# A change to a kernel

A Trainium2 kernel in raw Bass. Each change is traced through the code before it is run; then its result is given, and at the end why.

## The inputs

From the reference program:

~~~python
kernel_name = 'mk_flamingo_gated_d1_seqx_r4_173a1c'
~~~

The reference program's inputs, by name, type and shape:

~~~text
x: float32 [2, 1024, 256]
ctx_1024: float32 [2, 154, 256]
mask_BxS2_bf1: bool [2, 154]
g_xattn: float32 [1]
g_ffn: float32 [1]
L0_xattn_Wq: float32 [256, 256]
L0_xattn_bq: float32 [256]
L0_xattn_Wk: float32 [256, 256]
L0_xattn_bk: float32 [256]
L0_xattn_Wv: float32 [256, 256]
L0_xattn_bv: float32 [256]
L0_xattn_Wo: float32 [256, 256]
L0_xattn_bo: float32 [256]
L0_ffn_Wg: float32 [256, 8]
L0_ffn_W1: float32 [8, 256, 1024]
L0_ffn_b1: float32 [8, 1024]
L0_ffn_W2: float32 [8, 1024, 256]
L0_ffn_b2: float32 [8, 256]
~~~

## The kernel

This version passes the check below. Parts that the changes do not touch are left out, as marked.

~~~python
from contextlib import ExitStack
import concourse.bass as bass
import numpy as np
from concourse import mybir
P = 128
F32, F16, I32, U8 = mybir.dt.float32, mybir.dt.float16, mybir.dt.int32, mybir.dt.uint8
ALU = mybir.AluOpType
ACT = mybir.ActivationFunctionType
AX_X = mybir.AxisListType.X
N_HEADS = 16
TOP_K = 2
EPS = 1e-5
RSQRT_MAGIC = 0x5F3759DF
MASKED = -10000.0
TILES_PER_UNIT = 2
def build(nc, x, ctx, mask, g_xattn, g_ffn, wq, bq, wk, bk, wv, bv, wo, bo, wg, w1, b1, w2, b2, out):
    B, L, D = x.shape
    S = ctx.shape[1]
    E = wg.shape[1]
    F = w1.shape[2]
    N = B * L
    T = N // P
    HD = D // N_HEADS
    KC = D // P
    NPAIR = N_HEADS // 2
    UT = TILES_PER_UNIT * P
    U = N // UT
    UNITS_PER_BATCH = L // UT
    S2 = S - P
    SP = P + 32
    FC = F // P
    NT = (N * TOP_K + E * (P - 1)) // P
    TAB = NT + 2
    W_CHUNK = 1024
    W_SCALE = 64.0
    PLACES = 8
    LOOP = (NT - 5) // 2
    assert NT % 2 == 1
    assert D == 256 and HD == 16 and 0 < S2 <= 32 and E == 8
    ROW_ONE = 96
    ROW_MAX = 97
    ROWS = ROW_MAX + N_HEADS
    SCORE_SCALE = 1.0 / float(np.sqrt(HD))
    MASK_ADDEND = MASKED / SCORE_SCALE
    x_t = x.rearrange("b l d -> (b l) d").rearrange("(t p) d -> p t d", p=P)
    out_t = out[0:N, :].rearrange("(t p) d -> p t d", p=P)
    xn2_dram = nc.dram_tensor("xn2_scratch", [N, D], F32).ap()
    xn2_t = xn2_dram.rearrange("(t p) d -> p t d", p=P)
    es = ExitStack()
    with es:
        def sb(name, shape, dt=F32):
            return es.enter_context(nc.sbuf_tensor(name, shape, dt))
        def sem(name):
            return es.enter_context(nc.semaphore(name))
        X = sb("X", [P, T, D])
# ... lines 56 to 61 left out
        Z = sb("Z", [P, T, E])
# ... lines 63 to 66 left out
        with ExitStack() as es_setup:
# ... lines 68 to 71 left out
            WT_kv = sb("WT_kv", [P, 2, KC, D])
            ctxT = sb("ctxT", [P, KC, B, SP])
            ctxT_late = sb("ctxT_late", [P, KC, B, 4, SP - P])
            b1_nat = sb("b1_nat", [E * FC, P])
            bias_k, bias_v, bias_v_pad = sb("bias_k", [P, KC]), sb("bias_v", [P, D]), sb("bias_v_pad", [P, D])
# ... lines 77 to 83 left out
        with ExitStack() as es_attn:
            outer, es = es, es_attn
            WT_qo = sb("WT_qo", [P, 2, KC, D])
            kst = sb("kst", [P, B, NPAIR, 2, SP], F16)
            kst_late = sb("kst_late", [P, B, NPAIR, 2 * (SP - P)], F16)
            v_a = sb("v_a", [P, B, N_HEADS, HD + 1])
            v_b = sb("v_b", [P, B, 4, 4, HD + 1])
# ... lines 91 to 107 left out
            before = sb("before", [P, P], F16)
# ... lines 109 to 139 left out
        bank = [es.enter_context(nc.psum_tensor(f"bank{i}", [P, 512], F32)) for i in range(8)]
        XT_BANKS, Y_BANKS, H_BANKS = bank[4:6], bank[6:8], (bank[0:2], bank[2:4])
        INIT_BANKS = (bank[0], bank[1], bank[3], bank[6])
        S2_BANKS, PV_BANKS, A_BANK, Q_BANK, S1_BANKS = bank[0:2], bank[2:4], bank[4], bank[5], bank[6:8]
        x_loaded = [sem(f"x_loaded{u}") for u in range(U)]
        ctx_loaded, w_loaded, bias_loaded = sem("ctx_loaded"), sem("w_loaded"), sem("bias_loaded")
        zeroed, consts_made, select_made = sem("zeroed"), sem("consts_made"), sem("select_made")
        mask_row_made, tanh_made = sem("mask_row_made"), sem("tanh_made")
        setup_filled, setup_evac_act, setup_evac_dve = sem("setup_filled"), sem("setup_evac_act"), sem("setup_evac_dve")
        kv_filled, kv_made, kst_landed, kst_mid_landed, mask_made = sem("kv_filled"), sem("kv_made"), sem("kst_landed"), sem("kst_mid_landed"), sem("mask_made")
        v_made, ctx_late_made, kst_late_made = sem("v_made"), sem("ctx_late_made"), sem("kst_late_made")
        bo_gated = sem("bo_gated")
        dve_step = sem("dve_step")
        ln1_done, x_biased = sem("ln1_done"), sem("x_biased")
        a_filled, a_evac, q_filled, q_high, q_free = sem("a_filled"), sem("a_evac"), sem("q_filled"), sem("q_high"), sem("q_free")
        qst_landed = [sem(f"qst_landed{i}") for i in range(3)]
        max_landed = [sem(f"max_landed{i}") for i in range(3)]
        s1_filled, rowmax_done, negmax_done = sem("s1_filled"), sem("rowmax_done"), sem("negmax_done")
        s2_filled, exp_done, pv_done, attn_normed = sem("s2_filled"), sem("exp_done"), sem("pv_done"), sem("attn_normed")
        x2_done, ln2_done = sem("x2_done"), sem("ln2_done")
        xn2_stored = sem("xn2_stored")
        consts2_made = sem("consts2_made")
        w_staged, w_used, w_ready = [sem("w_staged0"), sem("w_staged1")], sem("w_used"), sem("w_ready")
        w_high = sem("w_high")
        exp_z_made, chosen_made, comb_made = sem("exp_z_made"), sem("chosen_made"), sem("comb_made")
        ranked, combT_filled, combT_made = sem("ranked"), sem("combT_filled"), sem("combT_made")
        at_place_made, tab_filled, tables_made = sem("at_place_made"), sem("tab_filled"), sem("tables_made")
        init_filled, init_added, init_stored = sem("init_filled"), sem("init_added"), sem("init_stored")
        cols_made, gather_issued, scatter_issued = sem("cols_made"), sem("gather_issued"), sem("scatter_issued")
        gathered = [sem("gathered0"), sem("gathered1")]
        xt_filled, xh_made, xl_made = sem("xt_filled"), sem("xh_made"), sem("xl_made")
        h_filled, gelu_done, hh_made, hl_made = sem("h_filled"), sem("gelu_done"), sem("hh_made"), sem("hl_made")
        y_filled, y_half_made, y_made, scattered = sem("y_filled"), sem("y_half_made"), sem("y_made"), sem("scattered")
        ITEMS = NPAIR + 2
        MAX_ITEMS = 3
        FRAMES = range(-2, U + 1)
        def live(u):
            return 0 <= u < U
        A_USES = [(k, u + d) for u in FRAMES for k, d in (("xT", 2), ("attnT", -1), ("maxT", 1), ("xn2T", -1)) if live(u + d)]
        Q_USES = [(k, u + d) for u in FRAMES for k, d in (("q", 2), ("wo", -1), ("logits", -1)) if live(u + d)]
        a_nth = {use: n + 1 for n, use in enumerate(A_USES)}
        q_nth = {use: n + 1 for n, use in enumerate(Q_USES)}
        QST_PER_USE, MAX_PER_USE = 12 * 16, 2 * 16
        KST_LANDED, KST_MID_LANDED = 16 * 8 * 2 * KC, 16 * 8 * KC
        def item_heads(i):
            return ("pair", i if i < 4 else i - 1) if i % 5 != 4 else ("late", i // 5)
        chunks = [(w1[e, k * P:(k + 1) * P, :], W1H, W1L, (e * KC + k) * F) for e in range(E) for k in range(KC)]
        chunks += [(w2[e, k * P:(k + 4) * P, :].rearrange("(c p) d -> p c d", p=P), W2[:, 0, :], W2[:, 1, :], (e * FC + k) * D)
                   for e in range(E) for k in range(0, FC, 4)]
        W_SLOTS = {u: tuple(range(2 * (u + 3), ITEMS)) if u < 0 else (1, 2, 3, 4, 6, 7) for u in FRAMES}
        w_steps = [(u, i) for u in FRAMES for i in W_SLOTS[u]]
        assert len(w_steps) >= 2 * len(chunks)
        first_chunk = {u + 2: w_steps.index((u, W_SLOTS[u][0])) // 2 for u in FRAMES if live(u + 2)}
        bias_at = {n: u for u, n in first_chunk.items()}
        def stack_keys(engine, grp, src, c, landed):
            for r in range(8):
                row = 32 * grp + 16 * (r % 2)
                engine.dma_start(kst[row:row + 16, :, 4 * c + r // 2, r % 2, 0:S],
                                 src[16 * r:16 * r + 16, c, :].rearrange("p (b s) -> p b s", b=B)).then_inc(landed, 16)
        block = es.enter_context(nc.Block())
        @block.sync
        def _(sp):
            sp.dma_start(ctx_a[:, :, :], ctx[:, 0:P, :].rearrange("b s d -> s b d")).then_inc(ctx_loaded, 16)
            sp.dma_start(ctx_b[:, :, :], ctx[:, P:S, :].rearrange("b s d -> s b d")).then_inc(ctx_loaded, 16)
            for u in range(2):
                sp.dma_start(X[:, 2 * u:2 * u + 2, :], x_t[:, 2 * u:2 * u + 2, :]).then_inc(x_loaded[u], 16)
            for n, w in enumerate((wq, wk, wv, wo)):
                sp.dma_start(W_nat[:, n, :, :], w.rearrange("(c p) d -> p c d", p=P)).then_inc(w_loaded, 16)
            for u in range(2, U):
                sp.dma_start(X[:, 2 * u:2 * u + 2, :], x_t[:, 2 * u:2 * u + 2, :]).then_inc(x_loaded[u], 16)
            sp.wait_ge(zeroed, 2)
            for c in range(KC):
                for grp, src in ((0, kh), (2, kl)):
                    sp.wait_ge(kv_made, 2 * c + grp // 2 + 1)
                    stack_keys(sp, grp, src, c, kst_landed)
            for u in FRAMES:
                if live(u + 2):
                    v = u + 2
                    if v >= 3:
                        sp.wait_ge(s2_filled, ITEMS * (v - 2))
                    sp.wait_ge(q_high, v + 1)
                    for grp in (0, 2):
                        for r in range(4):
                            sp.dma_start(qst[v % 3][32 * grp:32 * grp + 32, r:NPAIR:4, :],
                                         qh[32 * r:32 * r + 32, :, :]).then_inc(qst_landed[v % 3], 16)
                    sp.wait_ge(q_free, q_nth["q", v])
                    for r in range(4):
                        sp.dma_start(qst[v % 3][32:64, r:NPAIR:4, :],
                                     ql[32 * r:32 * r + 32, :, :]).then_inc(qst_landed[v % 3], 16)
                if live(u + 1):
# ... lines 230 to 236 left out
                    v = u - 1
                    sp.wait_ge(ln2_done, v + 1)
                    sp.dma_start(xn2_t[:, 2 * v:2 * v + 2, :], xn2[:, :, :]).then_inc(xn2_stored, 16)
            for q in range(4):
                sp.wait_ge(init_added, 2 * q + 2)
                sp.dma_start(out_t[:, 4 * q:4 * q + 4, :], X[:, 4 * q:4 * q + 4, :]).then_inc(init_stored, 16)
            sp.dma_start(out[N:N + P, :], X[:, 0, :]).then_inc(init_stored, 16)
            sp.wait_ge(init_stored, 16 * 5)
        @block.gpsimd
        def _(pool):
            nc.gpsimd.memset(kst[:, 0, :, :, :], 0.0).then_inc(zeroed, 1)
            nc.gpsimd.memset(kst[:, 1, :, :, :], 0.0).then_inc(zeroed, 1)
            nc.gpsimd.memset(ident[:, :], 0.0).then_inc(zeroed, 1)
            nc.gpsimd.memset(pad_mask[:, :], 1.0).then_inc(zeroed, 1)
            pool.wait_ge(zeroed, 4)
            nc.gpsimd.affine_select(out=ident[:, :], in_=ident[:, :], compare_op=ALU.not_equal, fill=1.0, base=0,
                                    pattern=[[-1, P]], channel_multiplier=1).then_inc(consts_made, 1)
            for j in range(4):
                pool.wait_ge(consts_made, j + 1)
                part = pad_mask[32 * j:32 * j + 32, :]
                nc.gpsimd.affine_select(out=part, in_=part, compare_op=ALU.is_ge, fill=0.0, base=S2 - 1,
                                        pattern=[[0, 1]], channel_multiplier=-1).then_inc(consts_made, 1)
            pool.wait_ge(consts_made, 5)
            for b in range(B):
                if b:
                    pool.wait_ge(select_made, b)
                sel = kst[ROW_ONE:ROW_ONE + 32, b, :, :, 0:S].rearrange("p n a s -> p (n a) s")
                nc.gpsimd.affine_select(out=sel, in_=sel, compare_op=ALU.not_equal, fill=1.0, base=-1,
                                        pattern=[[-1, N_HEADS], [0, S]], channel_multiplier=1).then_inc(select_made, 1)
            def load(n):
                src = chunks[n][0]
                dst = W_stage[n % 2][:, :]
                if len(src.shape) == 3:
                    dst = dst.rearrange("p (c d) -> p c d", c=4)
                pool.dma_start(dst, src).then_inc(w_staged[n % 2], 16)
            load(0)
            load(1)
            for c in range(KC):
                pool.wait_ge(kv_made, 2 * c + 1)
                stack_keys(pool, 1, kh, c, kst_mid_landed)
            pool.wait_ge(bo_gated, 1)
            for n, (_, high, low, at) in enumerate(chunks):
                stage = W_stage[n % 2]
                if n in bias_at:
                    u = bias_at[n]
                    pool.wait_ge(ln1_done, u + 1)
                    nc.gpsimd.tensor_tensor(X[:, 2 * u:2 * u + 2, :], X[:, 2 * u:2 * u + 2, :],
                                            bias_o[:, :].unsqueeze(1).broadcast_to([P, 2, D]), ALU.add).then_inc(x_biased, 1)
                pool.wait_ge(w_high, n + 1)
                if n == E * KC:
                    pool.wait_ge(kst_late_made, 1)
                nc.gpsimd.tensor_tensor(low[:, at:at + W_CHUNK], stage[:, :], high[:, at:at + W_CHUNK], ALU.subtract).then_inc(w_ready, 1)
                if n + 2 < len(chunks):
                    pool.wait_ge(w_ready, n + 1)
                    load(n + 2)
            pool.wait_ge(q_free, len(Q_USES))
            pool.wait_ge(xn2_stored, 16 * U)
            nc.gpsimd.memset(ones[:, :], 1.0).then_inc(consts2_made, 1)
            nc.gpsimd.memset(before[:, :], 1.0).then_inc(consts2_made, 1)
            nc.gpsimd.memset(lower[:, :, :], 1.0).then_inc(consts2_made, 1)
            pool.wait_ge(consts2_made, 3)
            nc.gpsimd.affine_select(out=before[:, :], in_=before[:, :], compare_op=ALU.is_gt, fill=0.0, base=0,
                                    pattern=[[1, P]], channel_multiplier=-1).then_inc(consts2_made, 1)
            nc.gpsimd.affine_select(out=lower[:, :, :], in_=lower[:, :, :], compare_op=ALU.is_gt, fill=0.0, base=0,
                                    pattern=[[1, E], [-1, E]], channel_multiplier=0).then_inc(consts2_made, 1)
            exact = dict(allow_small_or_imprecise_dtypes=True)
            nc.gpsimd.iota(iota_slot[:, :], pattern=[[1, P]], base=0, channel_multiplier=0, **exact).then_inc(consts2_made, 1)
            nc.gpsimd.iota(iota_tile[:, :], pattern=[[1, TAB]], base=0, channel_multiplier=0, **exact).then_inc(consts2_made, 1)
            nc.gpsimd.iota(token_no[:, :], pattern=[[0, TOP_K], [P, T]], base=1, channel_multiplier=1, **exact).then_inc(consts2_made, 1)
            nc.gpsimd.iota(spare_row[:, :], pattern=[[0, 1]], base=N + 1, channel_multiplier=1, **exact).then_inc(consts2_made, 1)
            def gather(t, par):
                pool.wait_ge(cols_made, t + 1)
                pool.sem_inc(gather_issued, 1)
                nc.gpsimd.indirect_dma_start(out=xg[par][:, :], out_offset=None, in_=xn2_dram,
                                             in_offset=bass.IndirectOffsetOnAxis(ap=gather_col[par][:, 0:1], axis=0)
                                             ).then_inc(gathered[par], 16)
            def scatter(t, par, first=False):
                pool.wait_ge(y_made, t + 1)
                if not first:
                    pool.wait_ge(scattered, 16 * t)
                pool.sem_inc(scatter_issued, 1)
                nc.gpsimd.indirect_dma_start(out=out, out_offset=bass.IndirectOffsetOnAxis(ap=scatter_col[par][:, 0:1], axis=0),
                                             in_=y_sb[par][:, :], in_offset=None, compute_op=ALU.add).then_inc(scattered, 16)
            gather(0, 0)
            gather(1, 1)
            for t in range(2, 5):
                pool.wait_ge(xt_filled, t - 1)
                gather(t, t % 2)
            pool.wait_ge(init_stored, 16 * 5)
            def two_tiles(t, first=False):
                for d in range(2):
                    pool.wait_ge(xt_filled, t + (d + 3))
                    gather(t + (d + 4), 1 - d)
                    scatter(t + (d - 1), d, first=first and d == 0)
            two_tiles(1, first=True)
            with pool.Fori(0, LOOP) as pair:
                two_tiles(pair * 2 + 3)
            for t in range(NT - 3, NT):
                scatter(t, t % 2)
            pool.wait_ge(scattered, 16 * NT)
            for par in range(2):
                pool.wait_ge(gathered[par], 16 * ((TAB + 1 - par) // 2))
        BIAS_DMAS = 10
        @block.scalar
        def _(act):
# ... lines 342 to 354 left out
            for n in (0, 2, 4, 6):
                act.wait_ge(setup_filled, n + 1)
                if n == 0:
                    ins = nc.scalar.activation(ctxT[:, :, 0, 0:S], bank[0][:, 0:KC * SP].rearrange("p (c s) -> p c s", c=KC)[:, :, 0:S], ACT.Copy)
                elif n == 6:
                    ins = nc.scalar.activation(b1T[:, :], bank[6][:, 0:E * FC], ACT.Copy)
                else:
                    ins = nc.scalar.activation({2: WT_kv[:, 0, :, :], 4: WT_qo[:, 0, :, :]}[n].rearrange("p c d -> p (c d)"), bank[n][:, :], ACT.Copy)
                ins.then_inc(setup_evac_act, 1)
            act.wait_ge(select_made, 2)
            act.wait_ge(mask_made, 1)
            for b in range(B):
                nc.scalar.activation(kst[ROW_ONE:ROW_ONE + 1, b, :, :, 0:S].rearrange("p n a s -> p (n a) s"),
                                     mask_f[ROW_ONE:ROW_ONE + 1, b * S:(b + 1) * S].unsqueeze(1).broadcast_to([1, N_HEADS, S]),
                                     ACT.Copy, scale=-MASK_ADDEND, bias=MASK_ADDEND).then_inc(mask_row_made, 1)
            def weights_high(n, part):
                _, high, _, at = chunks[n]
                stage = W_stage[n % 2]
                if part == 0:
                    act.wait_ge(w_staged[n % 2], 16 * (n // 2 + 1))
                    nc.scalar.activation(high[:, at:at + W_CHUNK], stage[:, :], ACT.Copy, scale=W_SCALE)
                else:
                    nc.scalar.activation(stage[:, :], stage[:, :], ACT.Copy, scale=W_SCALE).then_inc(w_high, 1)
            for u in FRAMES:
                for i in range(ITEMS):
                    if live(u):
                        g = ITEMS * u + i
                        act.wait_ge(s2_filled, g + 1)
                        if g >= 3:
                            act.wait_ge(pv_done, g - 2)
                        nc.scalar.activation(probs[:, g % 3, :, :].rearrange("p a t -> p (a t)"), S2_BANKS[g % 2][:, :],
                                             ACT.Exp, scale=SCORE_SCALE).then_inc(exp_done, 1)
                    if i == 0 and live(u + 2):
                        v = u + 2
                        act.wait_ge(a_filled, a_nth["xT", v])
                        if v >= 1:
                            act.wait_ge(q_filled, q_nth["q", v - 1])
                        nc.scalar.activation(xnT[:, :, :].rearrange("p c t -> p (c t)"), A_BANK[:, :], ACT.Copy).then_inc(a_evac, 1)
                    if i == 2 and live(u - 1):
                        v = u - 1
                        act.wait_ge(a_filled, a_nth["attnT", v])
                        if v >= 1:
                            act.wait_ge(q_filled, q_nth["wo", v - 1])
                        nc.scalar.activation(attnT[:, :, :, :].rearrange("p j c t -> p (j c t)"), A_BANK[:, :], ACT.Copy).then_inc(a_evac, 1)
                    if i == 1 and live(u + 2):
                        v = u + 2
                        act.wait_ge(q_filled, q_nth["q", v])
# ... lines 402 to 405 left out
                        ins.then_inc(q_high, 1)
                    if i == 6 and live(u + 1):
                        v = u + 1
                        act.wait_ge(a_filled, a_nth["maxT", v])
                        if v >= 1:
                            act.wait_ge(max_landed[(v - 1) % 3], MAX_PER_USE * ((v - 1) // 3 + 1))
                        nc.scalar.activation(negmaxT[:, :], A_BANK[0:2 * N_HEADS, 0:P], ACT.Copy).then_inc(a_evac, 1)
                    if i in W_SLOTS[u]:
                        n, part = divmod(w_steps.index((u, i)), 2)
                        if n < len(chunks):
                            weights_high(n, part)
                    if i == 8 and live(u - 1):
                        v = u - 1
                        act.wait_ge(a_filled, a_nth["xn2T", v])
# ... lines 420 to 428 left out
            def to_high(t, par):
                act.wait_ge(xt_filled, t + 1)
                nc.scalar.activation(xh[par][:, :], XT_BANKS[par][:, 0:KC * P], ACT.Copy).then_inc(xh_made, 1)
            def gelu(t, par, warm=True):
                column = act.value_load(bias_col[0:1, bass.ds(t, 1)], min_val=0, max_val=(E - 1) * FC)
                if warm:
                    act.wait_ge(hl_made, 2 * t - 2)
                for half in range(2):
                    act.wait_ge(h_filled, 2 * t + half + 1)
                    for m in range(FC // 2 * half, FC // 2 * (half + 1)):
                        ins = nc.scalar.activation(h32[par][:, m * P:(m + 1) * P], H_BANKS[par][half][:, m % 4 * P:(m % 4 + 1) * P],
                                                   ACT.Gelu_apprx_tanh, scale=1.0 / W_SCALE, bias=b1T[:, bass.ds(column + m, 1)])
                    ins.then_inc(gelu_done, 1)
# ... lines 442 to 447 left out
            def two_tiles(t):
                to_high(t + 2, 1)
                gelu(t + 1, 0)
                to_high(t + 3, 0)
                gelu(t + 2, 1)
# ... lines 453 to 457 left out
        def _(dve):
            steps = [0]
            def step(ins):
                steps[0] += 1
                ins.then_inc(dve_step, 1)
                dve.wait_ge(dve_step, steps[0])
            for i in range(3):
                nc.vector.memset(qst[i][ROW_ONE:ROW_ONE + 1, :, :], 1.0)
            nc.vector.memset(ctxT[:, :, :, S:SP], 0.0)
            nc.vector.memset(v_a[:, :, :, :], 1.0)
            step(nc.vector.memset(v_b[:, :, :, :, :], 0.0))
# ... lines 469 to 472 left out
            dve.wait_ge(bias_loaded, 16 * BIAS_DMAS)
            nc.vector.tensor_copy(mask_f[:, :], mask_u8[:, :]).then_inc(mask_made, 1)
            nc.vector.tensor_scalar(bias_v_pad[:, :], bias_v[:, :], pad_mask[:, 0:1], None, ALU.mult)
            dve.wait_ge(tanh_made, 1)
            nc.vector.tensor_scalar(bias_o[:, :], bias_o[:, :], tanh_g[:, 0:1], None, ALU.mult).then_inc(bo_gated, 1)
            for n in (1, 3, 5):
                dve.wait_ge(setup_filled, n + 1)
                if n == 1:
                    ins = nc.vector.tensor_copy(ctxT[:, :, 1, 0:S], bank[1][:, 0:KC * SP].rearrange("p (c s) -> p c s", c=KC)[:, :, 0:S])
                else:
                    ins = nc.vector.tensor_copy({3: WT_kv[:, 1, :, :], 5: WT_qo[:, 1, :, :]}[n].rearrange("p c d -> p (c d)"), bank[n][:, :])
                ins.then_inc(setup_evac_dve, 1)
            dve.wait_ge(setup_evac_act, 1)
            dve.wait_ge(setup_evac_dve, 1)
            nc.vector.tensor_copy(ctxT_late[:, :, :, :, :].rearrange("p k b j s -> p (k b) j s"),
                                  ctxT[:, :, :, P:SP].rearrange("p k b s -> p (k b) s").unsqueeze(2).broadcast_to([P, KC * B, 4, SP - P])
                                  ).then_inc(ctx_late_made, 1)
            dve.wait_ge(mask_made, 1)
            for c in range(KC):
                dve.wait_ge(kv_filled, c + 1)
                step(nc.vector.scalar_tensor_tensor(out=kf[:, c, :], in0=bank[c][:, 0:B * S], scalar=bias_k[:, c:c + 1],
                                                    in1=mask_f[:, :], op0=ALU.add, op1=ALU.mult))
                nc.vector.tensor_copy(kh[:, c, :], kf[:, c, :]).then_inc(kv_made, 1)
                dve.wait_ge(kv_made, 2 * c + 1)
                nc.vector.tensor_tensor(kl[:, c, :], kf[:, c, :], kh[:, c, :], ALU.subtract).then_inc(kv_made, 1)
            dve.wait_ge(kv_filled, 3)
            nc.vector.tensor_tensor(v_a[:, :, :, 0:HD], bank[2][:, :].rearrange("p (b h d) -> p b h d", b=B, h=N_HEADS),
                                    bias_v[:, :].rearrange("p (h d) -> p h d", h=N_HEADS).unsqueeze(1).broadcast_to([P, B, N_HEADS, HD]),
                                    ALU.add).then_inc(v_made, 1)
            dve.wait_ge(kv_filled, 4)
            for b in range(B):
                for j in range(4):
                    rows = slice(32 * j, 32 * j + 32)
                    ins = nc.vector.scalar_tensor_tensor(
                        out=v_b[rows, b, :, j, 0:HD],
                        in0=bank[3][rows, b * D:(b + 1) * D].rearrange("p (q j d) -> p q j d", q=4, j=4)[:, :, j, :],
                        scalar=pad_mask[rows, 0:1],
                        in1=bias_v_pad[rows, :].rearrange("p (q j d) -> p q j d", q=4, j=4)[:, :, j, :],
                        op0=ALU.mult, op1=ALU.add)
            ins.then_inc(v_made, 1)
            dve.wait_ge(kst_landed, KST_LANDED)
            dve.wait_ge(kst_mid_landed, KST_MID_LANDED)
            dve.wait_ge(mask_row_made, B)
            nc.vector.tensor_copy(kst_late[:, :, :, :].rearrange("p b n (a s) -> p (b n a) s", a=2),
                                  kst[:, :, :, :, P:SP].rearrange("p b n a s -> p (b n a) s")).then_inc(kst_late_made, 1)
            def row_stats(src, n, stats, mv, var, rstd, newton, half_bits):
                for j in range(n):
                    ins = nc.vector.bn_stats(stats[:, j, :], src[:, j, :])
                step(ins)
                for j in range(n):
                    ins = nc.vector.bn_aggr(mv[:, j, :], stats[:, j, :])
                step(ins)
                step(nc.vector.tensor_scalar(var[:, :], mv[:, :, 1], EPS, None, ALU.add))
                step(nc.vector.tensor_scalar(half_bits[:, :], var[:, :].bitcast(I32), 1, None, ALU.logical_shift_right))
                nc.vector.tensor_scalar(var[:, :], var[:, :], -0.5, None, ALU.mult)
                step(nc.vector.tensor_scalar(rstd[:, :].bitcast(I32), half_bits[:, :], -1, RSQRT_MAGIC, ALU.mult, ALU.add))
                for _ in range(3):
                    step(nc.vector.tensor_tensor(newton[:, :], rstd[:, :], rstd[:, :], ALU.mult))
                    step(nc.vector.tensor_tensor(newton[:, :], newton[:, :], var[:, :], ALU.mult))
                    step(nc.vector.scalar_tensor_tensor(out=rstd[:, :], in0=newton[:, :], scalar=1.5, in1=rstd[:, :], op0=ALU.add, op1=ALU.mult))
            def normalise(dst, src, mv, rstd):
                for j in range(2):
                    ins = nc.vector.tensor_scalar(dst[:, j, :], src[:, j, :], mv[:, j, 0:1], rstd[:, j:j + 1], ALU.subtract, ALU.mult)
                return ins
            def layernorm1(v):
                if v >= 1:
                    dve.wait_ge(a_filled, a_nth["xT", v - 1])
                normalise(xn, X[:, 2 * v:2 * v + 2, :], mv1[:, 2 * v:2 * v + 2, :], rstd1[:, 2 * v:2 * v + 2]).then_inc(ln1_done, 1)
            for u in range(U):
                dve.wait_ge(x_loaded[u], 16)
            row_stats(X, T, stats1, mv1, var1, rstd1, newton1, half_bits1)
            layernorm1(0)
            for u in FRAMES:
                for i in range(ITEMS):
                    if i == 0 and live(u - 1):
                        v = u - 1
                        dve.wait_ge(pv_done, ITEMS * (v + 1))
                        if v >= 1:
                            dve.wait_ge(a_filled, a_nth["attnT", v - 1])
                        pv = [PV_BANKS[j][:, 0:N_HEADS * (HD + 1)].rearrange("p (h d) -> p h d", h=N_HEADS) for j in range(2)]
                        for j in range(2):
                            ins = nc.vector.reciprocal(recip[:, j, :].unsqueeze(2), pv[j][:, :, HD:HD + 1])
                        step(ins)
                        for j in range(2):
                            nc.vector.tensor_tensor(attn[:, j, :].rearrange("p (h d) -> p h d", h=N_HEADS), pv[j][:, :, 0:HD],
                                                    recip[:, j, :].unsqueeze(2).broadcast_to([P, N_HEADS, HD]),
                                                    ALU.mult).then_inc(attn_normed, 1)
                    if live(u + 1):
                        for n in range(MAX_ITEMS * i, min(MAX_ITEMS * (i + 1), 2 * NPAIR)):
                            g = 2 * NPAIR * (u + 1) + n
                            dve.wait_ge(s1_filled, g + 1)
                            nc.vector.reduce_max(rowmax[:, 2 * n:2 * n + 2],
                                                 S1_BANKS[g % 2][:, 0:2 * S].rearrange("p (a s) -> p a s", a=2),
                                                 AX_X).then_inc(rowmax_done, 1)
                    if i == 2 and live(u + 2):
                        v = u + 2
                        dve.wait_ge(q_high, v + 1)
                        if v >= 1:
                            dve.wait_ge(qst_landed[(v - 1) % 3], QST_PER_USE * ((v - 1) // 3 + 1))
                        for c in range(KC):
                            ins = nc.vector.scalar_tensor_tensor(out=ql[:, c, :], in0=Q_BANK[:, c * UT:(c + 1) * UT], scalar=bias_q[:, c:c + 1],
                                                                 in1=qh[:, c, :], op0=ALU.add, op1=ALU.subtract)
                        ins.then_inc(q_free, 1)
                    if i == 4 and live(u - 1):
                        v = u - 1
                        dve.wait_ge(q_filled, q_nth["wo", v])
                        dve.wait_ge(x_biased, v + 1)
                        unit = X[:, 2 * v:2 * v + 2, :].rearrange("p j d -> p (j d)")
                        nc.vector.scalar_tensor_tensor(out=unit, in0=Q_BANK[:, :], scalar=tanh_g[:, 0:1], in1=unit,
                                                       op0=ALU.mult, op1=ALU.add).then_inc(q_free, 1)
                    if i == 5 and live(u + 1):
                        v = u + 1
                        dve.wait_ge(rowmax_done, 2 * NPAIR * (v + 1))
                        if v >= 1:
                            dve.wait_ge(a_filled, a_nth["maxT", v - 1])
                        nc.vector.tensor_scalar(negmax[:, :], rowmax[:, :], -1.0, None, ALU.mult).then_inc(negmax_done, 1)
                    if i == 5 and live(u - 1):
                        v = u - 1
                        dve.wait_ge(q_free, q_nth["wo", v])
                        if v >= 1:
                            dve.wait_ge(xn2_stored, 16 * v)
                            dve.wait_ge(a_filled, a_nth["xn2T", v - 1])
                        unit = X[:, 2 * v:2 * v + 2, :]
                        row_stats(unit, 2, stats, mv, var, rstd, newton, half_bits)
                        normalise(xn2, unit, mv, rstd).then_inc(ln2_done, 1)
                    if i == 7 and live(u + 3):
                        layernorm1(u + 3)
                    if i == 9 and live(u - 1):
                        v = u - 1
                        dve.wait_ge(q_filled, q_nth["logits", v])
                        nc.vector.tensor_copy(Z[:, 2 * v:2 * v + 2, :].rearrange("p j e -> p (j e)"), Q_BANK[:, 0:2 * E]).then_inc(q_free, 1)
            dve.wait_ge(exp_z_made, 1)
            step(nc.vector.tensor_scalar(exp_z[:, :, :], exp_z[:, :, :], 1.0, None, ALU.add))
            step(nc.vector.reciprocal(sig[:, :, :], exp_z[:, :, :]))
            mine = sig[:, :, :].unsqueeze(3).broadcast_to([P, T, E, E])
            other = sig[:, :, :].unsqueeze(2).broadcast_to([P, T, E, E])
            nc.vector.tensor_tensor(ahead[:, :, :, :], other, mine, ALU.is_gt)
            step(nc.vector.tensor_tensor(tie[:, :, :, :], other, mine, ALU.is_equal))
            dve.wait_ge(consts2_made, 9)
            flat = "p t a b -> p t (a b)"
            step(nc.vector.tensor_tensor(tie[:, :, :, :].rearrange(flat), tie[:, :, :, :].rearrange(flat),
                                         lower[:, :, :].rearrange("p a b -> p (a b)").unsqueeze(1).broadcast_to([P, T, E * E]), ALU.mult))
            step(nc.vector.tensor_tensor(ahead[:, :, :, :].rearrange(flat), ahead[:, :, :, :].rearrange(flat), tie[:, :, :, :].rearrange(flat), ALU.add))
            step(nc.vector.reduce_sum(rank[:, :], ahead[:, :, :, :].rearrange("p t a b -> p (t a) b"), AX_X))
            nc.vector.tensor_scalar(chosen16[:, :], rank[:, :], float(TOP_K), None, ALU.is_lt).then_inc(chosen_made, 1)
            for k in range(TOP_K):
                nc.vector.tensor_scalar(chosen[:, k, :], rank[:, :], float(k), None, ALU.is_equal)
            dve.wait_ge(chosen_made, 1)
            nc.vector.tensor_tensor(combine[:, :, :].rearrange("p t e -> p (t e)"), sig[:, :, :].rearrange("p t e -> p (t e)"),
                                    chosen16[:, :], ALU.mult).then_inc(comb_made, 1)
            dve.wait_ge(ranked, 2)
            nc.vector.memset(no_add[:, :], 0.0)
            step(nc.vector.tensor_scalar(n_int[:, :], bank[1][:, 0:E], float(P - 1), None, ALU.add))
            step(nc.vector.tensor_scalar(n_int[:, :], n_int[:, :], 7, None, ALU.logical_shift_right))
            step(nc.vector.tensor_copy(n_tiles[:, :], n_int[:, :]))
            step(nc.vector.tensor_tensor_scan(out=tile_end[:, :], data0=n_tiles[:, :], data1=no_add[:, :], initial=0.0, op0=ALU.add, op1=ALU.add))
            step(nc.vector.tensor_tensor(tile_base[:, :], tile_end[:, :], n_tiles[:, :], ALU.subtract))
            step(nc.vector.tensor_scalar(tile_base[:, :], tile_base[:, :], float(P), None, ALU.mult))
            step(nc.vector.tensor_tensor(slot_e[:, :].rearrange("p (t e) -> p t e", e=E), bank[0][:, 0:T * E].rearrange("p (t e) -> p t e", e=E),
                                         tile_base[:, :].unsqueeze(1).broadcast_to([P, T, E]), ALU.add))
            for src, dst in ((slot_e[:, :], slot), (sig[:, :, :].rearrange("p t e -> p (t e)"), gate)):
                step(nc.vector.tensor_tensor(picked[:, :, :], chosen[:, :, :], src.unsqueeze(1).broadcast_to([P, TOP_K, T * E]), ALU.mult))
                step(nc.vector.reduce_sum(dst[:, :], picked[:, :, :].rearrange("p k (t e) -> p (k t) e", e=E), AX_X))
            step(nc.vector.tensor_copy(slot_i[:, :], slot[:, :]))
            nc.vector.tensor_scalar(tile_i[:, :], slot_i[:, :], 7, None, ALU.logical_shift_right)
            step(nc.vector.tensor_scalar(place_i[:, :], slot_i[:, :], P - 1, None, ALU.bitwise_and))
            nc.vector.tensor_copy(tile_f[:, :], tile_i[:, :])
            step(nc.vector.tensor_copy(place_f[:, :], place_i[:, :]))
            M = TOP_K * T
# ... lines 642 to 660 left out
            def cols(t, par, warm=True):
                if warm:
                    dve.wait_ge(scattered, 16 * (t - 1))
                nc.vector.tensor_copy(scatter_col[par][:, :], scatter_tab[:, bass.ds(t, 1)])
            def gather_cols(t, par, wait):
                if wait is not None:
                    dve.wait_ge(gathered[par], wait)
                nc.vector.tensor_copy(gather_col[par][:, :], gather_tab[:, bass.ds(t, 1)]).then_inc(cols_made, 1)
            def to_low(t, par):
                dve.wait_ge(xh_made, t + 1)
                nc.vector.tensor_tensor(xl[par][:, :], XT_BANKS[par][:, 0:KC * P], xh[par][:, :], ALU.subtract).then_inc(xl_made, 1)
            def split_h(t, par, half, warm=True):
                cut = slice(FC // 2 * P * half, FC // 2 * P * (half + 1))
                dve.wait_ge(gelu_done, 2 * t + half + 1)
                if warm and half == 0:
                    dve.wait_ge(y_filled, t - 1)
                nc.vector.tensor_copy(hh[par][:, cut], h32[par][:, cut]).then_inc(hh_made, 1)
                dve.wait_ge(hh_made, 2 * t + half + 1)
                nc.vector.tensor_tensor(hl[par][:, cut], h32[par][:, cut], hh[par][:, cut], ALU.subtract).then_inc(hl_made, 1)
            def weigh_y(t, par, warm=True):
                dve.wait_ge(y_filled, t + 1)
                cols(t, par, warm)
                gate = gate_tab[:, bass.ds(t, 1)]
                nc.vector.tensor_scalar(y_sb[par][:, :], Y_BANKS[par][:, 0:D], gate, None, ALU.mult).then_inc(y_half_made, 1)
                dve.wait_ge(y_half_made, t + 1)
                nc.vector.scalar_tensor_tensor(out=y_sb[par][:, :], in0=Y_BANKS[par][:, D:2 * D], scalar=gate, in1=y_sb[par][:, :],
                                               op0=ALU.mult, op1=ALU.add).then_inc(y_made, 1)
# ... lines 688 to 704 left out
            def iteration(t, par, wait, warm=True):
                weigh_y(t - 1, 1 - par, warm=warm)
                gather_cols(t + 4, par, wait)
                split_h(t, par, 1)
                to_low(t + 2, par)
                split_h(t + 1, 1 - par, 0)
            def two_tiles(t, first=False):
                iteration(t, 1, 8 * (t + 1) + 16, warm=not first)
                iteration(t + 1, 0, 8 * (t + 1) + 32, warm=not first)
# ... lines 714 to 723 left out
        def _(pe):
            pe.wait_ge(consts_made, 1)
            pe.wait_ge(ctx_loaded, 32)
            for b in range(B):
                for c in range(KC):
                    nc.tensor.transpose(bank[b][:, c * SP:c * SP + P], ctx_a[:, b, c * P:(c + 1) * P], ident[:, :])
                    ins = nc.tensor.transpose(bank[b][:, c * SP + P:c * SP + S], ctx_b[:, b, c * P:(c + 1) * P], ident[0:S2, 0:S2])
                ins.then_inc(setup_filled, 1)
            pe.wait_ge(w_loaded, 64)
# ... lines 733 to 756 left out
            def a_use(kind, v):
                n = a_nth[kind, v]
                if n >= 2:
                    pe.wait_ge(a_evac, n - 1)
            def q_use(kind, v):
                n = q_nth[kind, v]
                if n >= 2:
                    pe.wait_ge(q_free, n - 1)
            def softmax_v(g):
                u, i = divmod(g, ITEMS)
                kind, n = item_heads(i)
                b = u // UNITS_PER_BATCH
                pe.wait_ge(exp_done, g + 1)
                if i == 0:
                    if u >= 1:
                        pe.wait_ge(attn_normed, 2 * u)
                    else:
                        pe.wait_ge(v_made, 2)
                for j in range(2):
                    for a in range(2):
                        lhs = probs[:, g % 3, a, j * P:(j + 1) * P]
                        if kind == "pair":
                            h = 2 * n + a
                            dst, rhs = PV_BANKS[j][:, h * (HD + 1):(h + 1) * (HD + 1)], v_a[:, b, h, :]
                        else:
                            q = 2 * n + a
                            dst, rhs = PV_BANKS[j][:, 4 * q * (HD + 1):4 * (q + 1) * (HD + 1)], v_b[:, b, q, :, :].rearrange("p j d -> p (j d)")
                        ins = nc.tensor.matmul(dst, lhs, rhs, start=(i == 0 and a == 0), stop=(kind == "late"), skip_group_check=True)
                ins.then_inc(pv_done, 1)
            def max_scores(v, n):
# ... lines 787 to 789 left out
                if n == 0:
                    pe.wait_ge(qst_landed[v % 3], QST_PER_USE * (v // 3 + 1))
                    if v == 0:
                        pe.wait_ge(kst_landed, KST_LANDED)
                        pe.wait_ge(kst_mid_landed, KST_MID_LANDED)
                        pe.wait_ge(mask_row_made, B)
                if g >= 2:
                    pe.wait_ge(rowmax_done, g - 1)
                nc.tensor.matmul(S1_BANKS[g % 2][:, 0:2 * S].rearrange("p (a s) -> p a s", a=2), qst[v % 3][0:ROW_MAX, p, j * P:(j + 1) * P],
                                 kst[0:ROW_MAX, b, p, :, 0:S], start=True, stop=True).then_inc(s1_filled, 1)
            for u in FRAMES:
                for i in range(ITEMS):
                    if i == 0 and live(u - 1):
                        softmax_v(ITEMS * u - 1)
                    if live(u):
                        g = ITEMS * u + i
                        b = u // UNITS_PER_BATCH
                        kind, n = item_heads(i)
# ... lines 808 to 811 left out
                        if g == 4:
                            pe.wait_ge(kst_late_made, 1)
                        dst = S2_BANKS[g % 2]
                        if kind == "pair":
                            for a in range(2):
                                ins = nc.tensor.matmul(dst[:, a * UT:(a + 1) * UT], kst[0:ROWS, b, n, a, 0:P], qst[u % 3][0:ROWS, n, :],
                                                       start=True, stop=True)
                        else:
                            for p in range(4 * n, 4 * n + 4):
                                half, q = p % 2, (p // 2) % 2
                                ins = nc.tensor.matmul(dst[64 * half:64 * half + 64, q * UT:(q + 1) * UT], kst_late[0:ROWS, b, p, :],
                                                       qst[u % 3][0:ROWS, p, :], start=True, stop=True)
                        ins.then_inc(s2_filled, 1)
                    n = MAX_ITEMS * i
                    if live(u + 1):
                        for m in range(n, min(n + 2, 2 * NPAIR)):
                            max_scores(u + 1, m)
                    if i >= 1 and live(u):
                        softmax_v(ITEMS * u + i - 1)
                    if live(u + 1):
                        for m in range(n + 2, min(n + MAX_ITEMS, 2 * NPAIR)):
                            max_scores(u + 1, m)
                    if i == 0 and live(u + 2):
                        v = u + 2
                        a_use("xT", v)
# ... lines 837 to 840 left out
                        ins.then_inc(a_filled, 1)
                    if i == 1 and live(u + 2):
                        v = u + 2
                        q_use("q", v)
# ... lines 845 to 848 left out
                        ins.then_inc(q_filled, 1)
                    if i == 2 and live(u - 1):
                        v = u - 1
                        a_use("attnT", v)
# ... lines 853 to 856 left out
                        ins.then_inc(a_filled, 1)
                    if i == 3 and live(u - 1):
                        v = u - 1
                        q_use("wo", v)
# ... lines 861 to 864 left out
                        ins.then_inc(q_filled, 1)
                    if i == 6 and live(u + 1):
                        v = u + 1
                        a_use("maxT", v)
                        pe.wait_ge(negmax_done, v + 1)
                        nc.tensor.transpose(A_BANK[0:2 * N_HEADS, 0:P], negmax[:, :], ident[:, :]).then_inc(a_filled, 1)
                    if i == 8 and live(u - 1):
                        v = u - 1
                        a_use("xn2T", v)
# ... lines 874 to 877 left out
                        ins.then_inc(a_filled, 1)
                    if i == 9 and live(u - 1):
                        v = u - 1
                        q_use("logits", v)
# ... lines 882 to 913 left out
            def turn(t, par, nth, warm=True):
                pe.wait_ge(gathered[par], nth)
                if warm:
                    pe.wait_ge(xl_made, t - 1)
                for c in range(KC):
                    ins = nc.tensor.transpose(XT_BANKS[par][:, c * P:(c + 1) * P], xg[par][:, c * P:(c + 1) * P], ident[:, :])
                ins.then_inc(xt_filled, 1)
            def weights_of(t):
                return pe.value_load(weight_col[0:1, bass.ds(t, 1)], min_val=0, max_val=(E - 1) * KC * F)
            def layer1(t, par, m, base, warm=True):
                half = m // (FC // 2)
                if warm and m % (FC // 2) == 0:
                    pe.wait_ge(gelu_done, 2 * t + half - 3)
                dst = H_BANKS[par][half][:, m % 4 * P:(m % 4 + 1) * P]
# ... lines 928 to 936 left out
            def layer2(t, par, m, base, warm=True):
                if warm and m == 0:
                    pe.wait_ge(y_made, t - 1)
                if m % (FC // 2) == 0:
                    pe.wait_ge(hl_made, 2 * t + m // (FC // 2) + 1)
                cut = slice(m * P, (m + 1) * P)
                both = W2[:, :, bass.ds(base + m * D, D)]
                nc.tensor.matmul(Y_BANKS[par][:, :].rearrange("p (v d) -> p v d", v=2), hh[par][:, cut], both,
                                 start=(m == 0), stop=(m == FC - 1), skip_group_check=True)
                ins = nc.tensor.matmul(Y_BANKS[par][:, 0:D], hl[par][:, cut], both[:, 0, :], start=False, stop=(m == FC - 1), skip_group_check=True)
                if m == FC - 1:
                    ins.then_inc(y_filled, 1)
            def both_layers(t, par, base, next_base, warm1=True, warm2=True):
                pe.wait_ge(xl_made, t + 2)
                for m in range(FC):
                    layer1(t + 1, 1 - par, m, next_base, warm=warm1)
                    layer2(t, par, m, base, warm=warm2)
# ... lines 954 to 964 left out
            def two_tiles(t, base, first=False):
                turn(t + 2, 1, 8 * (t + 1) + 16)
                next_base = weights_of(t + 1)
                both_layers(t, 1, base, next_base, warm2=not first)
                turn(t + 3, 0, 8 * (t + 1) + 32)
                last_base = weights_of(t + 2)
                both_layers(t + 1, 0, next_base, last_base)
                pe.reg_mov(weights_carried, last_base)
# ... lines 973 to 979 left out
_INS = ["x", "ctx_1024", "mask_BxS2_bf1", "g_xattn", "g_ffn", "L0_xattn_Wq", "L0_xattn_bq", "L0_xattn_Wk", "L0_xattn_bk",
        "L0_xattn_Wv", "L0_xattn_bv", "L0_xattn_Wo", "L0_xattn_bo", "L0_ffn_Wg", "L0_ffn_W1", "L0_ffn_b1", "L0_ffn_W2", "L0_ffn_b2"]
def kernel(**inputs):
# ... lines 983 to 988 left out
    for name in _INS:
# ... lines 990 to 993 left out
        args.append(nc.dram_tensor(f"in_{name}", a.shape, _mybir.dt.from_np(a.dtype), kind="ExternalInput").ap())
    B, L, D = inputs["x"].shape
    args.append(nc.dram_tensor("out_rows", (B * L + P, D), _mybir.dt.float32, kind="ExternalOutput").ap())
# ... lines 997 to 1000 left out
~~~

## The check

Each version is built for the chip and then run in the instruction-level simulator with its race detector on. The run must end, and the outputs must be finite and agree with the reference within bounds. A version can fail by a data race, a semaphore race, a deadlock, NaN or inf, wrong values, a read of memory that it has not written, or a refusal by the build. The simulator fills memory that was never written with NaN and refuses most reads of bytes that still belong to an earlier tile.

## Change 1, to the kernel above

~~~diff
--- before.py
+++ after.py
@@ -186,7 +186,7 @@
         chunks = [(w1[e, k * P:(k + 1) * P, :], W1H, W1L, (e * KC + k) * F) for e in range(E) for k in range(KC)]
         chunks += [(w2[e, k * P:(k + 4) * P, :].rearrange("(c p) d -> p c d", p=P), W2[:, 0, :], W2[:, 1, :], (e * FC + k) * D)
                    for e in range(E) for k in range(0, FC, 4)]
-        W_SLOTS = {u: tuple(range(2 * (u + 3), ITEMS)) if u < 0 else (1, 2, 3, 4, 6, 7) for u in FRAMES}
+        W_SLOTS = {u: tuple(range(2 * (u + 3), ITEMS)) if u < 0 else (1, 2, 4, 5, 7, 8) for u in FRAMES}
         w_steps = [(u, i) for u in FRAMES for i in W_SLOTS[u]]
         assert len(w_steps) >= 2 * len(chunks)
         first_chunk = {u + 2: w_steps.index((u, W_SLOTS[u][0])) // 2 for u in FRAMES if live(u + 2)}
@@ -510,11 +510,6 @@
                         in1=bias_v_pad[rows, :].rearrange("p (q j d) -> p q j d", q=4, j=4)[:, :, j, :],
                         op0=ALU.mult, op1=ALU.add)
             ins.then_inc(v_made, 1)
-            dve.wait_ge(kst_landed, KST_LANDED)
-            dve.wait_ge(kst_mid_landed, KST_MID_LANDED)
-            dve.wait_ge(mask_row_made, B)
-            nc.vector.tensor_copy(kst_late[:, :, :, :].rearrange("p b n (a s) -> p (b n a) s", a=2),
-                                  kst[:, :, :, :, P:SP].rearrange("p b n a s -> p (b n a) s")).then_inc(kst_late_made, 1)
             def row_stats(src, n, stats, mv, var, rstd, newton, half_bits):
                 for j in range(n):
                     ins = nc.vector.bn_stats(stats[:, j, :], src[:, j, :])
@@ -597,6 +592,12 @@
                         normalise(xn2, unit, mv, rstd).then_inc(ln2_done, 1)
                     if i == 7 and live(u + 3):
                         layernorm1(u + 3)
+                    if i == 9 and u == FRAMES[0]:
+                        dve.wait_ge(kst_landed, KST_LANDED)
+                        dve.wait_ge(kst_mid_landed, KST_MID_LANDED)
+                        dve.wait_ge(mask_row_made, B)
+                        nc.vector.tensor_copy(kst_late[:, :, :, :].rearrange("p b n (a s) -> p (b n a) s", a=2),
+                                              kst[:, :, :, :, P:SP].rearrange("p b n a s -> p (b n a) s")).then_inc(kst_late_made, 1)
                     if i == 9 and live(u - 1):
                         v = u - 1
                         dve.wait_ge(q_filled, q_nth["logits", v])
~~~

### Trace

**Step 1. The hunks.**
- Hunk 1: for `u >= 0`, `W_SLOTS[u]` goes from (1,2,3,4,6,7) to (1,2,4,5,7,8). It touches the ScalarE position of `weights_high` (`W_stage`, `W1H`, `W2`, `w_staged`, `w_high`), `w_steps`, `first_chunk` and `bias_at`.
- Hunk 2: removes from the VectorE setup the `kst` to `kst_late` copy, its increment of `kst_late_made`, and the waits on `kst_landed`, `kst_mid_landed`, `mask_row_made`.
- Hunk 3: inserts the same three waits and copy at `i == 9`, `u == FRAMES[0]` = -2.

**Step 2. Do the tables change?**
ITEMS = 10. Frame -2 has `range(2,10)`, 8 steps. Frame -1 has `range(4,10)`, 6 steps. Later frames still have 6 each. The output store covers 4×4 tiles, so T = 16, U = 8, and the total is 8 + 6 + 9×6 = 68 before and after. `b1_nat` is `[E*FC, P]` and `dst` in `layer1` uses 2×4 blocks, which fits FC = 8: 16 + 16 = 32 chunks, 64 steps needed, and the assert holds. First indices are 0, 8, 14, 20, ..., so `first_chunk` = {0:0, 1:4, 2:7, 3:10, 4:13, 5:16, 6:19, 7:22}, unchanged. Every frame starts on an even step, so frame u ≥ 0 carries chunks 7+3u, 8+3u, 9+3u, now at items (1,2), (4,5), (7,8). Frame 8 starts at step 62: chunk 31 is at items 1 and 2, the rest are skipped by `n < len(chunks)`. The 32 increments of `w_high` remain.

**Step 3. Do the new slots close a wait cycle?**
Part 0 of chunk n waits on `w_staged[n % 2]`, which needs `load(n)`. GpSimd issues that in trip n-2, after `w_high >= n-1`, and after `ln1_done >= u+1` when n-2 or an earlier chunk is in `bias_at`.
- Chunk 9+3u (part 0 now at item 7, formerly 6) needs GpSimd trip 7+3u, which waits on `ln1_done >= u+3`. That is `layernorm1(u+2)`, issued by VectorE at frame u-1, item 7. It lies a frame earlier.
- Chunk 8+3u needs trip 6+3u and chunk 7+3u needs trip 5+3u: their `w_high` counts come from earlier ScalarE positions.

In the other direction, VectorE at frame u, item 4 waits on `x_biased >= u` (v = u-1). The bias add of unit v sits at the head of trip `first_chunk[v]`, needing `w_high >= first_chunk[v]`. For v = 0 nothing; for v = 3 (frame 4) chunk 9, finished at frame 0, item 8; for v = 7 (frame 8) chunk 21, finished at frame 4, item 8. All lie frames ahead of the wait, so no cycle forms.

**Step 4. Do the ScalarE neighbours change dangerously?**
Part 0 reads `stage` and writes `high` with no increment; part 1 scales `stage` in place and increments `w_high`. The Trainium skill page "PSUM — Partial Sum Buffer" states that the ScalarE queue is strict FIFO, so part 1 follows part 0. The pair is one item apart in every new slot, as (1,2), (3,4), (6,7) were; in frame 8 and negative frames nothing moved. Between part 0 at item 7 and part 1 at item 8 lies one exp on `probs`. After part 1 at item 8 comes the `xn2T` evacuation, whose buffers in the printed lines are not the stage. This is a read followed by a write on one engine, with no new read-after-write. `w_staged` waits stay at `16 * (n // 2 + 1)`, and `load(n + 2)` is still gated by `w_ready >= n+1`, so only one DMA per stage semaphore is in flight.

**Step 5. Can the moved copy's waits be met?**
- `kst_landed` = 16·8·2·2 = 512: SP issues 32 DMAs after `zeroed >= 2` and `kv_made`, before its frame loop.
- `kst_mid_landed` = 256: GpSimd issues 16 DMAs before the chunk loop.
- `mask_row_made` = B: ScalarE, before its frame loop.

None depends on VectorE work past the `kv_made` increments. Each wait is on the final count, so no other increments can satisfy it. VectorE in frame -2 runs only `ql` of unit 0 (item 2) and `layernorm1(1)` (item 7) ahead of the copy; `live(-1)` is false, so no `reduce_max`. `ql` needs `q_high >= 1`, from ScalarE item 1, from PE `xT` and `q` of unit 0. `layernorm1(1)` needs `a_filled >= 1`. PE reaches these without `kst_late_made`. The copy is reachable.

**Step 6. The consumers of `kst_late_made`.**
PE: `if g == 4: pe.wait_ge(kst_late_made, 1)`, frame 0, item 4, the first "late" item (`4 % 5 == 4`), ahead of the first read of `kst_late`. GpSimd: `if n == E * KC` = 16, whose `w_high >= 17` comes at frame 3, item 2. The first W2 high write is ScalarE's chunk 16, part 0, at frame 3, item 1, unmoved, after exps that follow PE's wait at g = 4. The semaphore is incremented exactly once (`u == -2`, `i == 9`). Both consumers remain behind it.

**Step 7. What else did the removed waits order?**
The waits formerly preceded `row_stats(X, ...)`, `layernorm1(0)`, `ql(0)` and `layernorm1(1)`. These now may run while the stacking DMAs still read `kh`, `kl` and write `kst`. The `ExitStack` scopes and the `kst_late_made` wait before the W2 low writes show that some buffers share bytes across phases. Question: do these four write bytes that the DMAs, or ScalarE's mask row, still read? They write `stats1`, `mv1`, `var1`, `rstd1`, `newton1`, `half_bits1`, `xn`, `ql`; downstream ScalarE writes `xnT`, `qh` and SP writes `qst`. The declarations of these, and of `kh`, `kl`, `kf`, `mask_f` (lines 56–139 in part), are left out. The printed lines give one indication: setup tiles are evidently overlaid with W2, and `WT_qo`, `kst`, `v_a`, `v_b` of the attention scope are written during setup while `WT_kv` and `ctxT` are live, so the attention scope does not overlay the setup scope. No printed line shows an overlap.

**Step 8. PSUM order in frame -2.**
PE's `xT` into `bank[4]` and `q` into `bank[5]` can start earlier. Setup evacuations of these banks are `setup_evac_act` (n = 4) and `setup_evac_dve` (n = 5). `layernorm1(0)` still follows VectorE's `step` waits in `row_stats`, after its bank 5 copy. `kv_filled` waits on VectorE precede it; PE's waits in lines 733–756 are left out. `bank[6]` (`b1T`) is first reused by `max_scores`, which keeps its own three waits at `v == 0`. Those waits on PE are untouched.

**Step 9. Reads of the copy.**
`kst[..., P:SP]` is zeroed by GpSimd memsets, ordered through `zeroed`, then SP's DMAs and `select_made` into `mask_row_made`. Operands are identical to the old instruction. PE reads `kst` concurrently in frame -1: read against read in SBUF. VectorE neighbours `layernorm1(1)` and the next `reduce_max` touch `xn`, `rowmax`, S1 banks, none shared.

**Step 10. Weighing.**
No fault is certain. The riskiest new access is the PE read of `kst_late`, closed by `pe.wait_ge(kst_late_made, 1)` at g = 4, with the copy itself behind its three waits. The residual risk is an unseen buffer overlap (step 7), a possible data race. The forecast is a pass.

Verdict before the run: it passes the check (chance of passing: 86 in 100).

### Result

The version failed with a data race.

~~~text
RaceCondition: Serialization hazard (Pool instruction with Q7 core 0 reading SBUF partitions 96-111 then Pool instruction with Q7 core 6 reading SBUF partitions 96-111): the earlier instruction is Pool instruction #16 and engine Pool is only synchronized with Pool instructions through #15 when the current instruction issues; two Q7 cores both reading, or both writing, the same 16 SBUF partitions at the same time can corrupt data and hang the Pool engine (seen on trn2 hardware). Make the Pool engine wait for the earlier instruction's completion before it issues the current one.
Earlier instruction:
I-293 :  PL TensorScalarAffineSelect out=[dt.float16@kst_set+494080:[[5120, 32], [160, 16], [1, 154]]] in=[R[Pool_val_1065353216_294], dt.float16@kst_set+494080:[[5120, 32], [160, 16], [1, 154]]] base=-1 pattern=[[-1, 16], [0, 154]] channel_multiplier=1 compare_op=AluOpType.not_equal fill_value=nan  update:S[select_made]++1
Current instruction:
I-318 :  PL TensorTensor wait:S[ln1_done]>=1 out=[dt.float32@X_set:[[4096, 128], [1, 512]]] in=[dt.float32@X_set:[[4096, 128], [1, 512]], dt.float32@bias_o_set:[[256, 128], [0, 2], [1, 256]]] op=AluOpType.add  update:S[x_biased]++1
~~~

## Trying a fix

The earlier instruction, Pool #16, is the second `affine_select` on `kst`: 494080 = 96·5120 + 2560, so b = 1, partitions from 96, with core 0 on 96-111. The current one is unit 0's bias add, starting at partition 0, with core 6 on 96-111. GpSimd waits on `select_made` only for b = 0 (hence #15). Before, `ln1_done >= 1` brought the rest: ScalarE waits `select_made >= 2`, then increments `mask_row_made`, for which VectorE waited ahead of `layernorm1(0)`. Hunk 2 removed that wait, so `ln1_done` no longer implies the select's completion. A repair must make GpSimd wait for `select_made` at B before the chunk loop. Restoring VectorE's wait would also do, but would partly undo the move. No other printed Pool site shows this slip.

~~~diff
--- before.py
+++ after.py
@@ -275,4 +275,5 @@
                 pool.wait_ge(kv_made, 2 * c + 1)
                 stack_keys(pool, 1, kh, c, kst_mid_landed)
+            pool.wait_ge(select_made, B)
             pool.wait_ge(bo_gated, 1)
             for n, (_, high, low, at) in enumerate(chunks):
~~~

The wait stands ahead of the first Pool compute instruction after the selects, so both have completed before any bias add or subtraction. `select_made` gets exactly B increments, all from earlier GpSimd instructions, so the wait can neither hang nor be met early, and it needs no space. What remains is a second fault behind the first: another order that VectorE's removed waits carried, perhaps over a buffer in left-out lines. The printed consumers keep their own waits, so a pass is likely. Chance of passing: 88 in 100.

The patched version passed the check.

The run confirms that one wait closes the reported hazard and that the moved copy and the new `W_SLOTS` pass together; neither was run without the other, and the patched version was not run on a chip. The patch is a cure: it orders the pair itself and gives up no part of the change. The text before the diff said that a repair must wait before the chunk loop; that is too strict, since a wait for `select_made` at B anywhere after the selects and ahead of the first bias add orders the pair, as VectorE's old wait did by a chain. The next compute instruction is already the bias add of unit 0, since `first_chunk` maps 0 to chunk 0.

## Why change 1 failed

The deciding rule comes from the message: two Q7 cores must not both read, or both write, the same 16 SBUF partitions at once, even of different tensors. The Trainium skill page "GPSIMD Engine Reference" states that consecutive Pool instructions are no barrier between cores. The only protection before the change was the chain through ScalarE and VectorE into `ln1_done`. On trn2 such a meeting has been seen to corrupt data and hang the engine; whether the two meet depends on timing.

On a chip. This version was not run on one; the verdict is the simulator's.

The trace in hindsight. Step 7 asked "What else did the removed waits order?" and searched only for bytes that `row_stats`, `layernorm1` and `ql` and their listed followers touch. It never listed the waiters on `ln1_done`. One is `pool.wait_ge(ln1_done, u + 1)`, which step 3 used for cycles only. The printed GpSimd block shows `if b: pool.wait_ge(select_made, b)` leaving the last select unawaited, and a select that starts at `ROW_ONE` before a bias add over all partitions.

Step 9 even named the link "`select_made` into `mask_row_made`", but applied it only to the copy. Step 10 then called the PE read of `kst_late`, which is guarded, the riskiest new access. Its residual risk, "an unseen buffer overlap", was not the fault: the patched version keeps the moved copy and passes.

Steps 5 and 6 hold: the moved copy is reachable and its consumers stay behind `kst_late_made`.

To carry over. When a wait is moved later on one engine, list every increment that now precedes it and follow each to its waiters on other engines. On GpSimd, look for two compute instructions whose operands start at different partitions, so that different cores both read, or both write, the same 16 SBUF partitions; check that the earlier one is still awaited, directly or by a chain, before the later one issues.
